# A change to a kernel

A Trainium2 kernel in raw Bass. Each change is traced through the code before it is run; then its result is given, and at the end why.

## The inputs

From the reference program:

~~~python
kernel_name = 'mk_decoder_postln_d1_seqx_r4_871be3'
~~~

The reference program's inputs, by name, type and shape:

~~~text
x: float32 [4, 1024, 256]
ctx_1024: float32 [4, 154, 256]
L0_attn_Wq: float32 [16, 256, 64]
L0_attn_Wk: float32 [16, 256, 64]
L0_attn_Wv: float32 [16, 256, 64]
L0_attn_Wp: float32 [1024, 256]
L0_attn_bp: float32 [256]
L0_xattn_conv_w: float32 [4, 256, 256]
L0_xattn_conv_b: float32 [256]
L0_ffn_Wg: float32 [256, 8]
L0_ffn_W1: float32 [8, 256, 1024]
L0_ffn_W2: float32 [8, 1024, 256]
~~~

## The kernel

This version passes the check below. Parts that the changes do not touch are left out, as marked.

~~~python
import concourse.bass as bass
from concourse import mybir
from contextlib import ExitStack
F32 = mybir.dt.float32
F32R = mybir.dt.float32r
ACT = mybir.ActivationFunctionType
ALU = mybir.AluOpType
AX = mybir.AxisListType
P = 128
BANK = 512
EARLY_BATCHES = 2
HILO = 2
QK_BITES = 4
V_BITES = 4
IT_BITES = 2 * QK_BITES + V_BITES
Q0, Q1, K0, K1 = range(QK_BITES)
BITE_SLOTS = ((1, 2, 3, 5), (1, 2, 3, 5, 6, 7, 9, 10))
def bites_to(pair, of_it):
    return IT_BITES * of_it + (QK_BITES if pair == 0 else IT_BITES)
def v_bites_to(of_it):
    return IT_BITES * of_it + QK_BITES + V_BITES
def wait(eng, sem, value):
    if isinstance(value, int) and value <= 0:
        return
    eng.wait_ge(sem, value)
def wait_then(eng, sem, value, passed):
    wait(eng, sem, value)
    if not isinstance(value, int):
        eng.sem_inc(passed, 1)
def build_constants(nc, ctx):
    ident = ctx.enter_context(nc.sbuf_tensor("ident", [P, P], F32))
    ident_zeroed = ctx.enter_context(nc.semaphore("ident_zeroed"))
    ident_ready = ctx.enter_context(nc.semaphore("ident_ready"))
    passed = ctx.enter_context(nc.semaphore("passed"))
    return ident, ident_zeroed, ident_ready, passed
def build_attention(nc, x, xT_parts, Wq, Wk, Wv, o_dram, const, xT, qk_hi, qk_lo, early):
    B, _, _, KC, N = xT_parts.shape
    H, D, E = Wq.shape
    TILES = N // P
    HP = TILES
    CH = BANK // P
    PAIR_T = 2 * TILES
    IT_T = 2 * PAIR_T
    ITS = B * H // 4
    PER_BATCH = H // 4
    NT = ITS * IT_T
    PAIRS = 2 * ITS
    SCALE = E ** -0.5
    CHUNKS = NT // CH
    T_PAIRS = TILES // 2
    GROUPS = B * T_PAIRS
    ASM = 12
    assert 2 * E == P and HP == 8 and SCALE == 0.125
    ident, ident_zeroed, ident_ready, _ = const
    FIRST_WORK = [("x^T", g) for g in range(T_PAIRS)] + [("bite", k) for k in range(QK_BITES)]
    rest = iter(range(T_PAIRS, GROUPS))
    FIRST_WORK += [("x^T", next(rest)) for _ in range(T_PAIRS)]
    for k in range(V_BITES):
        FIRST_WORK.append(("bite", QK_BITES + k))
        FIRST_WORK += [("x^T", next(rest)) for _ in range((GROUPS - 2 * T_PAIRS) // V_BITES)]
    with ExitStack() as ctx:
        def sb(name, shape, dt=F32):
            return ctx.enter_context(nc.sbuf_tensor(name, shape, dt))
        def sem(name):
            return ctx.enter_context(nc.semaphore(name))
        w_raw = sb("w_raw", [P, 2, KC, 2 * E])
        w_hi = sb("w_hi", [P, 2, KC, 2 * E], F32R)
        w_lo = sb("w_lo", [P, 2, KC, 2 * E], F32R)
        wv_raw = sb("wv_raw", [P, KC, 4 * E])
        wv_hi = sb("wv_hi", [P, KC, 4 * E], F32R)
        wv_lo = sb("wv_lo", [P, KC, 4 * E], F32R)
        q_st = sb("q_st", [P, 2, 2, N], F32R)
        k_hh = sb("k_hh", [P, 2, 2, N], F32R)
        k_ll = sb("k_ll", [P, 2, 2, N], F32R)
        v_st = sb("v_st", [P, 3, HP, 2, HILO, E], F32R)
        probs = sb("probs", [P, 2, N])
        pT_hi = sb("pT_hi", [P, 2, HP, BANK], F32R)
        pT_lo = sb("pT_lo", [P, 2, HP, BANK], F32R)
        oT = sb("oT", [P, 2, BANK])
        o_sum = sb("o_sum", [P, CH, E])
        o_out = sb("o_out", [P, 2, TILES, 2 * E])
        neg_max = sb("neg_max", [P, 4])
        row_sum = sb("row_sum", [P, IT_T])
        inv_sum = sb("inv_sum", [P, CH])
        scores = [ctx.enter_context(nc.psum_tensor(f"scores{i}", [P, N], F32)) for i in range(2)]
        pT_ps = [ctx.enter_context(nc.psum_tensor(f"pT_ps{i}", [P, CH, P], F32)) for i in range(2)]
        av_ps = ctx.enter_context(nc.psum_tensor("av_ps", [P, BANK], F32))
        misc_ps = ctx.enter_context(nc.psum_tensor("misc_ps", [P, BANK], F32))
        x_tok = [buf.rearrange("p (t d) -> p t d", d=D)
                 for buf in (probs[:, :, :].rearrange("p a n -> p (a n)"),
                             o_out[:, :, :, :].rearrange("p a t e -> p (a t e)"))]
        def xT_place(b):
            if b == 0:
                return xT[:, 0], xT[:, 1]
            if b == 3:
                return q_st[:, 1], k_hh[:, 1]
            both = (pT_lo[:, b - 1].rearrange("p m n -> p (m n)")
                    .rearrange("p (a k n) -> p a k n", a=HILO, k=KC))
            return both[:, 0], both[:, 1]
        FIRST_BANKS = (misc_ps, av_ps)
        xT_ps = [bank[:, 0:BANK].rearrange("p (k n) -> p k n", k=KC) for bank in scores]
        x_in = [sem(f"x_in{b}") for b in range(B)]
        x_half_in = sem("x_half_in")
        x_transposed = sem("x_transposed")
        xT_high_done = sem("xT_high_done")
# ... lines 106 to 114 left out
        xT_loaded = sem("xT_loaded")
        qk_laid = sem("qk_laid")
        scores_ready = sem("scores_ready")
        max_ready = sem("max_ready")
# ... lines 119 to 122 left out
        av_ready = sem("av_ready")
        oT_done = sem("oT_done")
        fold_ready = sem("fold_ready")
        fold_read = sem("fold_read")
        inv_done = sem("inv_done")
# ... lines 128 to 133 left out
        def run(eng, slot):
            for tt in range(IT_T):
                slot(0, tt)
            with eng.Fori(1, ITS - 1) as it:
                for tt in range(IT_T):
                    slot(it, tt)
            for tt in range(IT_T):
                slot(ITS - 1, tt)
            for tt in range(IT_T, IT_T + CH + 2):
                slot(ITS - 1, tt)
        def exists(it, tt, ahead=0):
            return not (isinstance(it, int) and it == ITS - 1 and tt + ahead >= IT_T)
        def bite_of(pair, u):
            return BITE_SLOTS[pair].index(u) if u in BITE_SLOTS[pair] else None
        def bites_before(it, pair, u):
            return bites_to(pair, it) + (V_BITES if pair == 0 else 0) + sum(x < u for x in BITE_SLOTS[pair])
        def v_view(bank):
            return bank[:, :].rearrange("p (m a h e) -> p a m h e", m=2, a=2, h=2)
        def v_part(k, part):
            mts = slice(2 * (k - QK_BITES), 2 * (k - QK_BITES) + 2)
            return v_st[:, 0:2, mts, :, part, :]
        @block.sync
        def _(sp):
            def load_w(g, head):
                wait_then(sp, w_split, g, const[3])
                for i, w in enumerate((Wq, Wk)):
                    for k in range(KC):
                        sp.dma_start(w_raw[:, i, k, :].rearrange("p (h e) -> p h e", h=2),
                                     w[bass.ds(head, 2), k * P:(k + 1) * P, :].rearrange("h d e -> d h e")
                                     ).then_inc(w_loaded, 16)
            def load_wv(it, head):
                wait_then(sp, wv_split, it, const[3])
                for k in range(KC):
                    sp.dma_start(wv_raw[:, k, :].rearrange("p (h e) -> p h e", h=4),
                                 Wv[bass.ds(head, 4), k * P:(k + 1) * P, :].rearrange("h d e -> d h e")
                                 ).then_inc(wv_loaded, 16)
            def move_v(it):
                wait_then(sp, bite_lo_done, v_bites_to(it), const[3])
                wait(sp, av_ready, 8 * it)
                sp.dma_start(v_st[:, 2].rearrange("p m h a e -> p (m h a e)").bitcast(F32),
                             v_st[:, 1].rearrange("p m h a e -> p (m h a e)").bitcast(F32)).then_inc(v_moved, 16)
            def load_xT(batch):
                sp.dma_start(xT[:, :, :, :].rearrange("p a k n -> p (a k n)").bitcast(F32),
                             xT_parts[bass.ds(batch, 1)].rearrange("b p a k n -> p (b a k n)")
                             ).then_inc(xT_loaded, 16)
            def lay_out(g, par, bites):
                wait_then(sp, bite_lo_done, bites, const[3])
                wait(sp, scores_ready, PAIR_T * (g - 1))
                lay_out_q(par)
                lay_out_k(par)
            lo, hi = slice(0, E), slice(E, P)
            def lay_out_q(par):
                for h in range(2):
                    rows = slice(h * E, (h + 1) * E)
                    for dst, src in ((q_st[lo, par, h], qk_hi[rows, 0]), (q_st[hi, par, h], qk_lo[rows, 0])):
                        sp.dma_start(dst.bitcast(F32), src.bitcast(F32)).then_inc(qk_laid, 16)
            def lay_out_k(par):
                for h in range(2):
                    rows = slice(h * E, (h + 1) * E)
                    for buf, src in ((k_hh, qk_hi[rows, 1]), (k_ll, qk_lo[rows, 1])):
                        for half in (lo, hi):
                            sp.dma_start(buf[half, par, h].bitcast(F32), src.bitcast(F32)).then_inc(qk_laid, 16)
            def store_o(g, par, batch, head):
                wait_then(sp, o_done, 4 * (g + 1), const[3])
                sp.dma_start(o_dram[bass.ds(batch, 1), :, bass.ds(head * E, 2 * E)]
                             .rearrange("b (t p) n -> p (b t) n", p=P), o_out[:, par]).then_inc(o_stored, 16)
            def step(it, s):
                g = 2 * it + s
                final = isinstance(it, int) and it == ITS - 1
                if not final:
                    nxt = it + 1
# ... lines 205 to 220 left out
            def store_xT(b):
                sp.wait_ge(xT_low_done, T_PAIRS * (b + 1))
                for part in range(HILO):
                    sp.dma_start(xT_parts[b, :, part], xT_place(b)[part].bitcast(F32)).then_inc(xT_stored[b], 16)
            def load_x(b):
                wait(sp, x_transposed, T_PAIRS * (b - 1))
                sp.dma_start(x_tok[b % 2], x[b].rearrange("(t p) d -> p t d", p=P)).then_inc(x_in[b], 16)
            half = TILES // 2
            x_rows = x[0].rearrange("(t p) d -> p t d", p=P)
            sp.dma_start(x_tok[0][:, 0:half], x_rows[:, 0:half]).then_inc(x_half_in, 16)
            load_w(0, 0)
            sp.dma_start(x_tok[0][:, half:], x_rows[:, half:]).then_inc(x_in[0], 16)
            load_wv(0, 0)
            load_x(1)
# ... lines 235 to 250 left out
            for s in range(2):
                step(ITS - 1, s)
            sp.wait_ge(qk_laid, 16 * ASM * PAIRS)
            early.load_wp(sp)
            sp.wait_ge(o_stored, 16 * (PAIRS - 1))
# ... lines 256 to 260 left out
        def _(pool):
            def split_w(g, read):
                wait(pool, w_loaded, 4 * 16 * (g + 1))
                wait_then(pool, bite_ready, read, const[3])
                pool.tensor_copy(w_hi[:, :, :, :], w_raw[:, :, :, :]).then_inc(w_split_hi, 1)
                wait(pool, w_split_hi, g + 1)
                pool.tensor_tensor(w_lo[:, :, :, :], w_raw[:, :, :, :], w_hi[:, :, :, :].bitcast(F32),
                                   ALU.subtract).then_inc(w_split, 1)
            def split_wv(it):
                wait(pool, wv_loaded, 2 * 16 * (it + 1))
                wait_then(pool, bite_ready, v_bites_to(it - 1), const[3])
                pool.tensor_copy(wv_hi[:, :, :], wv_raw[:, :, :]).then_inc(wv_split_hi, 1)
                wait(pool, wv_split_hi, it + 1)
                pool.tensor_tensor(wv_lo[:, :, :], wv_raw[:, :, :], wv_hi[:, :, :].bitcast(F32),
                                   ALU.subtract).then_inc(wv_split, 1)
            def step(it):
                split_w(2 * it + 2, bites_to(1, it))
                split_wv(it + 1)
                split_w(2 * it + 3, bites_to(0, it + 1))
            pool.memset(ident[:, :], 0.0).then_inc(ident_zeroed, 1)
            pool.wait_ge(ident_zeroed, 1)
            pool.affine_select(out=ident[:, :], in_=ident[:, :], compare_op=ALU.not_equal, fill=1.0,
                               base=0, pattern=[[-1, P]], channel_multiplier=1).then_inc(ident_ready, 1)
            split_w(0, 0)
# ... lines 285 to 291 left out
        def _(pe):
            def misc_free(folds, bites):
                wait(pe, fold_read, folds)
                wait(pe, bite_lo_done, bites)
            def bite(g, k, of_it, bank):
                if k < QK_BITES:
                    wait(pe, w_split, g + 1)
                    i, c = divmod(k, 2)
                    cols = slice(c * BANK, (c + 1) * BANK)
                    for n, (w, part) in enumerate(((w_hi, 0), (w_lo, 0), (w_hi, 1))):
                        for kc in range(KC):
                            last = pe.matmul(bank[:, :], w[:, i, kc, :], xT[:, part, kc, cols],
                                             start=(n == 0 and kc == 0), stop=(n == 2 and kc == KC - 1))
                else:
# ... lines 306 to 313 left out
                last.then_inc(bite_ready, 1)
            def score(it, tt):
                T = it * IT_T + tt
                pair, u = divmod(tt, PAIR_T)
                h, j = divmod(u, TILES)
                par = pair % 2
                if u == 0:
                    wait(pe, qk_laid, 16 * ASM * ((T // PAIR_T if isinstance(T, int) else 2 * it + pair) + 1))
                wait(pe, probs_ready, T - 1)
                q = q_st[:, par, h, j * P:(j + 1) * P]
                for c in range(N // BANK):
                    cols = slice(c * BANK, (c + 1) * BANK)
                    pe.matmul(scores[tt % 2][:, cols], q, k_hh[:, par, h, cols], start=True, stop=False)
                    last = pe.matmul(scores[tt % 2][:, cols], q, k_ll[:, par, h, cols], start=False, stop=True)
                last.then_inc(scores_ready, 1)
            def slot(it, tt):
                T = it * IT_T + tt
                pair, u = divmod(tt, PAIR_T)
                first = isinstance(it, int) and it == 0
                if exists(it, tt, 2):
                    score(it, tt + 2)
                if exists(it, tt):
                    wait(pe, probs_ready, T + 1)
                    for half in range(2):
                        wait(pe, pT_lo_done, 2 * T + half - 1)
                        for m in range(CH):
                            mt = half * CH + m
                            last = pe.transpose(pT_ps[half][:, m, :], probs[:, tt % 2, mt * P:(mt + 1) * P],
                                                ident[:, :])
                        last.then_inc(pT_ready, 1)
                if (not first or tt >= CH) and exists(it, tt, -CH):
                    c, part = it * (IT_T // CH) + tt // CH - 1, tt % CH
                    cpar, ch = (tt // CH - 1) % 2, (tt // CH - 1) % 8
                    vpar, h = divmod(ch // 2, 2)
                    if part == 0:
                        wait(pe, pT_lo_done, 2 * CH * (c + 1))
                        wait(pe, oT_done, c)
                        of_it, of_pair = divmod((tt // CH - 1) // 4, 2)
                        if of_pair == 0:
                            wait(pe, bite_lo_done, v_bites_to(it + of_it))
                        else:
                            wait(pe, v_moved, 16 * (it + of_it + 1))
                    for mt in (2 * part, 2 * part + 1):
                        v = v_st[:, 2 * vpar, mt, h].rearrange("p a e -> p (a e)")
                        pe.matmul(av_ps[:, :], v, pT_hi[:, cpar, mt, :], start=(mt == 0), stop=False)
                        last = pe.matmul(av_ps[:, :], v, pT_lo[:, cpar, mt, :], start=False, stop=(mt == HP - 1))
                    if part == CH - 1:
                        last.then_inc(av_ready, 1)
                folds = it * (IT_T // CH) + tt // CH - 1
                k = bite_of(pair, u) if pair < 2 else None
                if k is not None and exists(it, tt, PAIR_T):
                    wait(pe, xT_loaded, 16 * (it + pair))
                    misc_free(folds, bites_before(it, pair, u))
                    bite(2 * it + pair + 1, k, it + pair, misc_ps)
                if tt % CH == 0 and (not first or tt >= 2 * CH) and exists(it, tt, -2 * CH):
                    f = folds - 1
                    wait(pe, oT_done, f + 1)
                    if exists(it, tt, PAIR_T):
                        done = bites_before(it, pair, u)
                    else:
                        done = bites_to(1, it)
                    misc_free(f, done)
                    for m in range(CH):
                        last = pe.transpose(misc_ps[:, m * P:(m + 1) * P],
                                            oT[:, (tt // CH) % 2, m * P:(m + 1) * P], ident[:, :])
                    last.then_inc(fold_ready, 1)
            pe.wait_ge(ident_ready, 1)
            for kind, n in FIRST_WORK:
                if kind == "bite":
                    pe.wait_ge(xT_low_done, T_PAIRS)
                    wait(pe, bite_lo_done, n - 1)
                    bite(0, n, 0, FIRST_BANKS[n % 2])
                else:
                    b, i = divmod(n, T_PAIRS)
# ... lines 388 to 392 left out
                    for t in range(2):
                        for k in range(KC):
                            last = pe.transpose(xT_ps[n % 2][:, k, t * P:(t + 1) * P],
                                                x_tok[b % 2][:, 2 * i + t, k * P:(k + 1) * P], ident[:, :])
                    last.then_inc(x_transposed, 1)
            pe.wait_ge(xT_low_done, GROUPS)
# ... lines 399 to 402 left out
        def _(act):
            def bite_hi(g, k, of_it, before, bank):
                wait(act, bite_ready, before + 1)
                if k < QK_BITES:
                    i, c = divmod(k, 2)
                    wait(act, qk_laid, 16 * ASM * g)
                    act.activation(qk_hi[:, i, c * BANK:(c + 1) * BANK], bank[:, :], ACT.Copy,
                                   scale=SCALE if i == 0 else 1.0).then_inc(bite_hi_done, 1)
                else:
                    wait(act, av_ready, 8 * of_it - 4)
                    wait(act, v_moved, 16 * of_it)
                    act.activation(v_part(k, 0), v_view(bank), ACT.Copy).then_inc(bite_hi_done, 1)
            def exp(it, tt):
                T = it * IT_T + tt
                wait(act, max_ready, T + 1)
                wait(act, pT_ready, 2 * (T - 1))
                act.activation(probs[:, tt % 2, :], scores[tt % 2][:, :], ACT.Exp,
                               bias=neg_max[:, tt % 4:tt % 4 + 1],
                               accum_out=row_sum[:, tt % IT_T:tt % IT_T + 1]).then_inc(probs_ready, 1)
            def slot(it, tt):
                T = it * IT_T + tt
                pair, u = divmod(tt, PAIR_T)
                first = isinstance(it, int) and it == 0
                k = bite_of(pair, u - 1) if pair < 2 else None
                if k is not None and exists(it, tt, PAIR_T):
                    bite_hi(2 * it + pair + 1, k, it + pair, bites_before(it, pair, u - 1), misc_ps)
                if tt % CH == 0 and (not first or tt >= 2 * CH) and exists(it, tt, -2 * CH):
                    c = it * (IT_T // CH) + tt // CH - 2
                    wait(act, av_ready, c + 1)
                    wait(act, fold_ready, c - 1)
                    act.activation(oT[:, (tt // CH) % 2, :], av_ps[:, :], ACT.Copy).then_inc(oT_done, 1)
                if isinstance(it, int) and it == ITS - 1 and tt == IT_T - CH:
                    act.wait_ge(bite_ready, bites_to(1, it))
                    early.split_wp_high(act)
                if exists(it, tt, 1):
                    exp(it, tt + 1)
                if exists(it, tt):
                    c = it * (IT_T // CH) + tt // CH
                    if tt % CH == 0:
                        wait(act, av_ready, c - 1)
                    for half in range(2):
                        wait(act, pT_ready, 2 * T + half + 1)
                        act.activation(pT_hi[:, (tt // CH) % 2, half * CH:(half + 1) * CH,
                                             (tt % CH) * P:(tt % CH + 1) * P],
                                       pT_ps[half][:, :, :], ACT.Copy).then_inc(pT_hi_done, 1)
            for kind, n in FIRST_WORK:
                if kind == "bite":
                    bite_hi(0, n, 0, n, FIRST_BANKS[n % 2])
                else:
                    b, i = divmod(n, T_PAIRS)
                    act.wait_ge(x_transposed, n + 1)
                    act.activation(xT_place(b)[0][:, :, i * 2 * P:(i + 1) * 2 * P], xT_ps[n % 2], ACT.Copy
                                   ).then_inc(xT_high_done, 1)
            exp(0, 0)
            run(act, slot)
        @block.vector
        def _(dve):
            def bite_lo(k, before, bank):
                wait(dve, bite_hi_done, before + 1)
                if k < QK_BITES:
                    i, c = divmod(k, 2)
                    cols = slice(c * BANK, (c + 1) * BANK)
                    dve.scalar_tensor_tensor(out=qk_lo[:, i, cols], in0=bank[:, :],
                                             scalar=SCALE if i == 0 else 1.0, in1=qk_hi[:, i, cols].bitcast(F32),
                                             op0=ALU.mult, op1=ALU.subtract).then_inc(bite_lo_done, 1)
                else:
                    dve.tensor_tensor(v_part(k, 1), v_view(bank), v_part(k, 0).bitcast(F32), ALU.subtract
                                      ).then_inc(bite_lo_done, 1)
            def maximum(it, tt):
                T = it * IT_T + tt
                wait(dve, scores_ready, T + 1)
                dve.tensor_reduce(neg_max[:, tt % 4:tt % 4 + 1], scores[tt % 2][:, :], AX.X, ALU.max,
                                  negate=True).then_inc(max_ready, 1)
            def slot(it, tt):
                T = it * IT_T + tt
                pair, u = divmod(tt, PAIR_T)
                first = isinstance(it, int) and it == 0
                k = bite_of(pair, u - 1) if pair < 2 else None
                if k is not None and exists(it, tt, PAIR_T):
                    bite_lo(k, bites_before(it, pair, u - 1), misc_ps)
                if tt % CH == 1 and (not first or tt >= 2 * CH) and exists(it, tt, -2 * CH - 1):
                    ft = tt // CH - 2
                    f = it * (IT_T // CH) + ft
                    fpair, ch = divmod(ft % (IT_T // CH), 4)
                    h, half = divmod(ch, 2)
                    sums = (ft * CH) % IT_T
                    wait(dve, o_done, f)
                    dve.reciprocal(inv_sum[:, :], row_sum[:, sums:sums + CH]).then_inc(inv_done, 1)
                    wait(dve, fold_ready, f + 1)
                    dve.tensor_reduce(o_sum[:, :, :], misc_ps[:, :].rearrange("p (m a e) -> p m e a", m=CH, a=2),
                                      AX.X, ALU.add).then_inc(fold_read, 1)
                    wait(dve, inv_done, f + 1)
                    wait(dve, fold_read, f + 1)
                    if ch == 0:
                        wait(dve, o_stored, 16 * (2 * it + (ft // 4) - 1))
                    dve.tensor_tensor(o_out[:, fpair, half * CH:(half + 1) * CH, h * E:(h + 1) * E],
                                      o_sum[:, :, :], inv_sum[:, :].rearrange("p (m a) -> p m a", a=1)
                                      .broadcast_to([P, CH, E]), ALU.mult).then_inc(o_done, 1)
                if exists(it, tt, 2):
                    maximum(it, tt + 2)
                if exists(it, tt):
                    if first and tt in (0, CH):
                        dve.wait_ge(xT_stored[1 + tt // CH], 16 * HILO)
                    for half in range(2):
                        wait(dve, pT_hi_done, 2 * T + half + 1)
                        where = (slice(None), (tt // CH) % 2, slice(half * CH, (half + 1) * CH),
                                 slice((tt % CH) * P, (tt % CH + 1) * P))
                        dve.tensor_tensor(pT_lo[where], pT_ps[half][:, :, :], pT_hi[where].bitcast(F32),
                                          ALU.subtract).then_inc(pT_lo_done, 1)
            for kind, n in FIRST_WORK:
                if kind == "bite":
                    bite_lo(n, n, FIRST_BANKS[n % 2])
                else:
# ... lines 516 to 518 left out
                    dve.tensor_tensor(xT_place(b)[1][:, :, cols], xT_ps[n % 2],
                                      xT_place(b)[0][:, :, cols].bitcast(F32), ALU.subtract).then_inc(xT_low_done, 1)
            maximum(0, 0)
            maximum(0, 1)
            run(dve, slot)
class ForProjection:
    RING = 3
    TILES = 2
    def __init__(self, nc, ctx, xT, qk_hi, qk_lo, o_dram, Wp):
        HE, D = Wp.shape
        CC = HE // P
# ... lines 530 to 536 left out
        self.wp_in = ctx.enter_context(nc.semaphore("wp_in"))
        self.wp_hi_done = ctx.enter_context(nc.semaphore("wp_hi_done"))
        self.wp_split = ctx.enter_context(nc.semaphore("wp_split"))
        self.o_in = [ctx.enter_context(nc.semaphore(f"o_in{i}")) for i in range(self.RING)]
    def load_wp(self, sp):
        for h in range(2):
            sp.dma_start(self.wp_raw[h * (P // 2):(h + 1) * (P // 2), :, :], self.wp_rows[h]).then_inc(self.wp_in, 16)
    def load_o(self, sp, s):
        sp.dma_start(self.o_tok[s % self.RING], self.o_rows[s * P:(s + 1) * P, :]).then_inc(self.o_in[s % self.RING], 16)
    def split_wp_high(self, act):
        act.wait_ge(self.wp_in, 32)
        act.activation(self.wp_hi, self.wp_raw, ACT.Copy).then_inc(self.wp_hi_done, 1)
    def split_wp_low(self, pool):
        pool.wait_ge(self.wp_hi_done, 1)
        pool.tensor_tensor(self.wp_lo, self.wp_raw, self.wp_hi.bitcast(F32), ALU.subtract).then_inc(self.wp_split, 1)
class ExpertWeights:
    PIECES = 4
    def __init__(self, nc, ctx, W1, W2):
        _, D, HID = W1.shape
        self.W1, self.W2 = W1, W2
        shapes = ([P, D // P, HID], [P, HID // P, D])
        self.raw = [ctx.enter_context(nc.sbuf_tensor(f"w{i + 1}_raw", s, F32)) for i, s in enumerate(shapes)]
        self.high = [ctx.enter_context(nc.sbuf_tensor(f"w{i + 1}_hi", s, F32R)) for i, s in enumerate(shapes)]
        self.low = [ctx.enter_context(nc.sbuf_tensor(f"w{i + 1}_lo", s, F32R)) for i, s in enumerate(shapes)]
        self.loaded = [ctx.enter_context(nc.semaphore(f"w{i + 1}_in")) for i in range(2)]
        self.high_done = [ctx.enter_context(nc.semaphore(f"w{i + 1}_hi_done")) for i in range(2)]
        self.split = [ctx.enter_context(nc.semaphore(f"w{i + 1}_split")) for i in range(2)]
    def load(self, sp, i, e):
        W = (self.W1, self.W2)[i]
        sp.dma_start(self.raw[i][:, :, :], W[e].rearrange("(k p) n -> p k n", p=P)).then_inc(self.loaded[i], 16)
    def piece(self, w, j):
        flat = w[:, :, :].rearrange("p a b -> p (a b)")
        size = flat.shape[1] // self.PIECES
        return flat[:, j * size:(j + 1) * size]
    def split_high(self, act, i, e, j):
        act.wait_ge(self.loaded[i], 16 * (e + 1))
        act.activation(self.piece(self.high[i], j), self.piece(self.raw[i], j), ACT.Copy
                       ).then_inc(self.high_done[i], 1)
    def split_low(self, pool, i, e):
        for j in range(self.PIECES):
            pool.wait_ge(self.high_done[i], self.PIECES * e + j + 1)
            pool.tensor_tensor(self.piece(self.low[i], j), self.piece(self.raw[i], j),
                               self.piece(self.high[i], j).bitcast(F32), ALU.subtract).then_inc(self.split[i], 1)
    def wait_split(self, eng, i, e):
        eng.wait_ge(self.split[i], self.PIECES * (e + 1))
def build_project_route(nc, o_dram, x, bp, ctx_in, conv_w, conv_b, Wg, x2, send_to, xe_dram, late_sent, early,
                        weights, const):
    B, N, D = x.shape
    HE = o_dram.shape[2]
    CC = HE // P
    S = ctx_in.shape[1]
    RATE = conv_w.shape[0]
    TILES = B * N // P
    TB = N // P
    HALF = N // 2
    TC = (S - RATE) // RATE + 1
    KC = D // P
    EX = Wg.shape[1]
    CAP = N // EX
    HT = HALF // P
    CT, CP = divmod(HALF - TC, P)
    MT, MP = divmod(N - S, P)
    SC = S - P * (TB - 1 - MT)
    SM = S % P
    RING = early.RING
    LAG = 2
    STEADY = dict(move=3, old=3, comp=5, stats=5, norm=6,
                  x2T=7, logits=8, gates=11, counts=12, places=13)
    NEXT_TO_LAST = dict(move=3, old=3, comp=5, stats=5, norm=6,
                        x2T=7, logits=8, gates=12, counts=12, places=15)
    LAST = dict(old=2, comp=3, move=3, stats=5, norm=6,
                x2T=6, logits=6, gates=7, counts=7, places=8)
    SLOTS = TILES + LAST["places"] + 1
    SCHEDULE = [STEADY] * (B - 2) + [NEXT_TO_LAST, LAST]
    GROUP = {b: 2 for b in range(B - 1)}
    GROUP[B - 1] = 4
    assert CT == HT - 1 and MT == TB - 2 and CP + TC == P and SC + MP == P and S == P + SM and MP + SM == P
    ident, _, _, _ = const
    ID, GATE = D, D + 1
    with ExitStack() as ctx:
        def sb(name, shape, dt=F32):
            return ctx.enter_context(nc.sbuf_tensor(name, shape, dt))
        def psum(name, shape):
            return ctx.enter_context(nc.psum_tensor(name, shape, F32))
        def sem(name):
            return ctx.enter_context(nc.semaphore(name))
# ... lines 623 to 643 left out
        before = sb("before", [P, P])
        ones = sb("ones", [P, P])
        rank = sb("rank", [P, EX])
        lower = sb("lower", [P, EX, EX])
# ... lines 648 to 669 left out
        row = sb("row", [P, TB])
# ... lines 671 to 674 left out
        def old_ps(b):
            bank = oT_ps[0][:, 0:4] if b == B - 1 else wide_ps[:, :, :, :].rearrange("p a k n -> p (a k) n")
            return bank.rearrange("p a n -> p (a n)").rearrange("p (k n) -> p k n", k=KC)
        def comp_ps(b):
            bank = oT_ps[0][:, 4:6] if b == B - 1 else wide_ps[:, 0]
            return bank.rearrange("p k n -> p (k n)")
        def x2T_ps(b, i):
            if b == B - 1:
                return oT_ps[1 - i][:, :, :].rearrange("p (a k) n -> p a k n", k=KC)
            return wide_ps[:, :, :, :]
        def x2T_sb(b, i):
            first = GROUP[b] * i if b == B - 1 else 0
            return x2T[:, first:first + GROUP[b], :, :]
        def logits_ps(b):
            bank = y_ps[0] if b == B - 1 else thin_ps
            return bank[:, 0:TB * EX].rearrange("p (t e) -> p t e", t=TB)
        def total_ps(b):
            bank = y_ps[0] if b == B - 1 else thin_ps
            return bank[:, TB * EX:(TB + 1) * EX]
# ... lines 694 to 737 left out
        MOVES = 4
        NEW = 3
        CONSTS = 8
        def stages(s):
            found = []
            for b in range(B):
                for name, k in SCHEDULE[b].items():
                    groups = TB // GROUP[b] if name in ("x2T", "logits", "norm") else 1
                    i = s - TB * (b + 1) - k
                    if b == B - 1:
                        found += [(b, name, i) for i in range(groups) if s == TB * (b + 1) + k]
                    elif 0 <= i < groups:
                        found.append((b, name, i))
            return found
        def groups_before(b, i):
            return sum(TB // GROUP[c] for c in range(b)) + i
        @block.sync
        def _(sp):
            def load_o(s):
                wait(sp, oT_ready, s - RING + 1)
                sp.dma_start(o_tok[s % RING], early.o_rows[s * P:(s + 1) * P, :]).then_inc(o_in[s % RING], 16)
            def load_x(b):
                sp.dma_start(x1_b[:, b], x[b].rearrange("(t p) d -> p t d", p=P)).then_inc(x_in[b], 16)
            def load_new(b):
                sp.dma_start(x2_b[CP:P, b, CT, :], conv_b.rearrange("(a n) -> a n", a=1).broadcast_to([TC, D])
                             ).then_inc(new_in[b], 16)
                sp.dma_start(x2_b[MP:P, b, MT, :], ctx_in[b, 0:SC, :]).then_inc(new_in[b], 16)
                sp.dma_start(x2_b[:, b, TB - 1, :], ctx_in[b, SC:S, :]).then_inc(new_in[b], 16)
# ... lines 766 to 792 left out
        def _(pool):
# ... lines 794 to 797 left out
            def add_bias(b):
                pool.wait_ge(x_in[b], 16)
                pool.tensor_tensor(x1_b[:, b], x1_b[:, b], bias, ALU.add).then_inc(xb_done, 1)
            for b in range(2):
                add_bias(b)
                if b == 0:
                    pool.memset(old_T[:, :, :, :], 0.0).then_inc(old_cleared, 1)
                    pool.iota(rank[:, :], pattern=[[-1, EX]], base=EX, channel_multiplier=0,
                              allow_small_or_imprecise_dtypes=True).then_inc(consts_set, 1)
                    pool.iota(base[:, :, :], pattern=[[CAP, B], [B * CAP, EX]], base=0, channel_multiplier=0,
                              allow_small_or_imprecise_dtypes=True).then_inc(consts_set, 1)
                    pool.iota(x2[:, :, ID:ID + 1].bitcast(mybir.dt.uint32), pattern=[[P, TILES]], base=0,
                              channel_multiplier=1).then_inc(consts_set, 1)
# ... lines 811 to 838 left out
        def _(pe):
# ... lines 840 to 869 left out
            def products(b, name, i):
# ... lines 871 to 881 left out
                if name == "counts":
# ... lines 883 to 886 left out
                    pe.matmul(total_ps(b), ones[:, :], tiles_before[:, TB, :], start=True,
                              stop=True).then_inc(count_ready, 1)
            for s in range(SLOTS):
                if s < TILES:
# ... lines 891 to 917 left out
        def _(act):
            act.wait_ge(consts_set, 1)
            def stage(b, name, i):
# ... lines 921 to 928 left out
                if name == "x2T":
                    n = groups_before(b, i)
                    act.wait_ge(x2T_ready, n + 1)
                    wait(act, logits_ready, groups_before(b, 0) if b == B - 1 else n)
                    act.activation(x2T_sb(b, i), x2T_ps(b, i), ACT.Copy).then_inc(x2T_done, 1)
                if name == "gates":
                    act.wait_ge(shifted, b + 1)
                    act.activation(gates[:, :, :], logits[:, :, :], ACT.Exp).then_inc(exp_done, 1)
            for s in range(SLOTS):
                if s < TILES:
                    act.wait_ge(oT_ready, s + 1)
                    wait(act, y_ready, s - LAG)
                    act.activation(oT_hi[:, s % (LAG + 1)], oT_ps[s % 2][:, :, :], ACT.Copy).then_inc(oT_hi_done, 1)
                for b_name_i in stages(s):
                    stage(*b_name_i)
# ... lines 944 to 953 left out
                if 0 <= tile < TILES:
                    par = tile % 2
                    act.wait_ge(shift_done, tile + 1)
                    act.activation(x1[:, tile, :], x1[:, tile, :], ACT.Identity, scale=scale[:, par:par + 1],
                                   bias=shift[:, par:par + 1]).then_inc(x1_done, 1)
        @block.vector
        def _(dve):
            steps = [0]
            def step(ins):
                steps[0] += 1
                ins.then_inc(dve_step, 1)
                dve.wait_ge(dve_step, steps[0])
            def spread(a):
                return a[:, :].rearrange("p (t a) -> p t a", a=1).broadcast_to([P, TB, EX])
            def over_tokens(a):
                return a[:, :].rearrange("p (a e) -> p a e", a=1).broadcast_to([P, TB, EX])
            def place_old(b):
                dve.wait_ge(old_ready, b + 1)
                dve.wait_ge(old_cleared, 1)
                wait(dve, comp_ready, b)
                for kc in range(KC):
                    last = dve.tensor_copy(old_T[:, :, kc, CP:P],
                                           old_ps(b)[:, kc, 0:TC * RATE].rearrange("p (t r) -> p r t", r=RATE))
                last.then_inc(old_placed, 1)
# ... lines 978 to 1000 left out
            def norm(b):
                dve.wait_ge(root2_done, b + 1)
                step(dve.reciprocal(scale2[:, :], root2[:, :]))
                if b < B - 1:
                    dve.scalar_tensor_tensor(out=shift2[:, :], in0=moments2[:, :, 0], scalar=-1.0,
                                             in1=scale2[:, :], op0=ALU.mult, op1=ALU.mult).then_inc(shift2_done, 1)
                    return
                for t in range(TB):
                    dve.tensor_scalar(x2_b[:, b, t, :], x2_b[:, b, t, :], moments2[:, t, 0:1],
                                      scale2[:, t:t + 1], ALU.subtract, ALU.mult).then_inc(x2_done, 1)
# ... lines 1011 to 1066 left out
            for s in range(SLOTS):
# ... lines 1068 to 1076 left out
                if 0 <= before_it < TILES:
                    par = before_it % 2
                    dve.wait_ge(root_done, before_it + 1)
                    wait(dve, x1_done, before_it - 1)
                    dve.reciprocal(scale[:, par:par + 1], root[:, par:par + 1]).then_inc(scale_done, 1)
                for b, name, i in reversed(stages(s)):
                    if name in steps_of and i == 0:
# ... lines 1084 to 1094 left out
                if 0 <= tile < TILES:
                    par = tile % 2
                    dve.wait_ge(z_done, tile + 1)
                    dve.bn_stats(stats[:, par, :], x1[:, tile, :]).then_inc(stats_done, 1)
                    dve.wait_ge(stats_done, tile + 1)
                    wait(dve, shift_done, tile - 1)
                    dve.bn_aggr(moments[:, par, :], stats[:, par, :]).then_inc(moments_done, 1)
def build_experts(nc, weights, x2, send_to, xe_dram, late_sent, out, const):
    EX, D, HID = weights.W1.shape
    B, N, _ = out.shape
    KC = D // P
    HC = HID // P
    ROWL = xe_dram.shape[1]
    ID, GATE = D, D + 1
    R = B * N // EX
    RT = R // P
    TB = N // P
    PASSES = [(0, 0, EARLY_BATCHES), (0, EARLY_BATCHES, RT)] + [(e, 0, RT) for e in range(1, EX)]
    assert RT == B
    XE_RING = 3
    assert R == BANK
    ident = const[0]
    with ExitStack() as ctx:
        def sb(name, shape, dt=F32):
            return ctx.enter_context(nc.sbuf_tensor(name, shape, dt))
        def sem(name):
            return ctx.enter_context(nc.semaphore(name))
        def split_pair(name, shape):
            return sb(name + "_hi", shape, F32R), sb(name + "_lo", shape, F32R)
# ... lines 1124 to 1134 left out
        xeT_ps = ctx.enter_context(nc.psum_tensor("xeT_ps", [P, KC, R], F32))
        h_ps = [ctx.enter_context(nc.psum_tensor(f"h_ps{i}", [P, R], F32)) for i in range(2)]
        y_ps = [ctx.enter_context(nc.psum_tensor(f"y_ps{i}", [P, D], F32)) for i in range(RT)]
# ... lines 1138 to 1156 left out
        def wait_sent(eng, e):
            if e >= 0:
                eng.wait_ge(sent[e % 2], 16 * RT * (e // 2 + 1))
        out_rows = out.rearrange("b n d -> (b n) d")
        LAST = HC - 1
# ... lines 1162 to 1164 left out
            def load_xe(e, tiles, done):
                wait_sent(sp, e - XE_RING)
                rows = xe_dram[e * R + tiles[0] * P:e * R + tiles[1] * P, :]
                sp.dma_start(xe[:, e % XE_RING, tiles[0]:tiles[1]], rows.rearrange("(t p) d -> p t d", p=P)
                             ).then_inc(done, 16)
# ... lines 1170 to 1182 left out
            def split_w1(e):
                pool.wait_ge(h_ready, HC * (e + 1))
                weights.split_low(pool, 0, e)
            def split_w2(e):
                wait(pool, y_ready, RT * e)
                weights.split_low(pool, 1, e)
            def send(e):
                for t in range(RT):
                    pool.wait_ge(out_done, RT * e + t + 1)
                    token = xe[:, e % XE_RING, t, ID:ID + 1].bitcast(mybir.dt.uint32)
                    pool.indirect_dma_start(out=out_rows, out_offset=bass.IndirectOffsetOnAxis(ap=token, axis=0),
                                            in_=y[:, e % 2, t, :], in_offset=None).then_inc(sent[e % 2], 16)
# ... lines 1195 to 1210 left out
            def transpose_rows(p):
                e, t0, t1 = PASSES[p]
                if p == 0:
                    pe.wait_ge(xe_first_in, 16)
                else:
                    pe.wait_ge(xe_in[e % XE_RING], 16 * (e // XE_RING + 1))
                wait(pe, xeT_done, p)
                for k in range(KC):
                    for t in range(t0, t1):
                        last = pe.transpose(xeT_ps[:, k, t * P:(t + 1) * P], xe[:, e % XE_RING, t, k * P:(k + 1) * P],
                                            ident[:, :])
                last.then_inc(xeT_ready, 1)
# ... lines 1223 to 1251 left out
        def _(act):
            def split_w1(e):
                act.wait_ge(h_ready, HC * (e + 1))
                for j in range(weights.PIECES):
                    weights.split_high(act, 0, e, j)
            def split_w2(e, j):
                wait(act, y_ready, RT * e)
                weights.split_high(act, 1, e, j)
            def rows_high(p):
                e, t0, t1 = PASSES[p]
                rows = slice(t0 * P, t1 * P)
                act.wait_ge(xeT_ready, p + 1)
                if e > 0:
                    act.wait_ge(h_ready, HC * p)
                act.activation(xeT[0][:, :, rows], xeT_ps[:, :, rows], ACT.Copy).then_inc(xeT_hi_done, 1)
            def take_root(e):
                act.wait_ge(eps_set, 1)
                act.wait_ge(moments_done, RT * (e + 1))
                wait(act, scale_done, e - 1)
                act.activation(root[:, e % 2, :], moments[:, e % 2, :, 1], ACT.Sqrt, bias=eps[:, :]
                               ).then_inc(root_done, 1)
# ... lines 1273 to 1293 left out
        def _(dve):
            dve.memset(eps[:, :], 1e-5).then_inc(eps_set, 1)
            def rows_low(p):
                rows = slice(PASSES[p][1] * P, PASSES[p][2] * P)
                dve.wait_ge(xeT_hi_done, p + 1)
                dve.tensor_tensor(xeT[1][:, :, rows], xeT_ps[:, :, rows], xeT[0][:, :, rows].bitcast(F32),
                                  ALU.subtract).then_inc(xeT_done, 1)
            def add_rows(e):
                for t in range(RT):
# ... lines 1303 to 1305 left out
                    dve.scalar_tensor_tensor(out=y[:, e % 2, t, :], in0=y_ps[t][:, :], scalar=rows[:, GATE:GATE + 1],
                                             in1=rows[:, 0:D], op0=ALU.mult, op1=ALU.add).then_inc(z_done, 1)
                for t in range(RT):
                    dve.wait_ge(z_done, RT * e + t + 1)
# ... lines 1310 to 1314 left out
            def norm(e):
                dve.wait_ge(root_done, e + 1)
                dve.reciprocal(scale[:, e % 2, :], root[:, e % 2, :]).then_inc(scale_done, 1)
                dve.wait_ge(scale_done, e + 1)
                for t in range(RT):
                    dve.tensor_scalar(y[:, e % 2, t, :], y[:, e % 2, t, :], moments[:, e % 2, t, 0:1],
                                      scale[:, e % 2, t:t + 1], ALU.subtract, ALU.mult).then_inc(out_done, 1)
            rows_low(0)
            for p, (e, t0, t1) in enumerate(PASSES):
                rows = slice(t0 * P, t1 * P)
                wait(dve, y_ready, RT * e)
                for c in range(HC):
                    n = p * HC + c
                    dve.wait_ge(gelu_done, n + 1)
                    dve.tensor_copy(h[0][:, c, rows], h_act[:, n % 2, rows]).then_inc(h_hi_done, 1)
                    dve.wait_ge(h_hi_done, n + 1)
                    dve.tensor_tensor(h[1][:, c, rows], h_act[:, n % 2, rows], h[0][:, c, rows].bitcast(F32),
# ... lines 1332 to 1340 left out
def build(nc, x, ctx_in, Wq, Wk, Wv, Wp, bp, conv_w, conv_b, Wg, W1, W2, out):
    B, N, D = x.shape
    H, _, E = Wq.shape
    HID = W1.shape[2]
    TILES = B * N // P
    ROWL = D + 4
    xT_parts = nc.dram_tensor("xT_parts", [B, P, HILO, D // P, N], F32, kind="Internal").ap()
    o_dram = nc.dram_tensor("o_tokens", [B, N, H * E], F32, kind="Internal").ap()
    xe_dram = nc.dram_tensor("expert_rows", [B * N, ROWL], F32, kind="Internal").ap()
    with ExitStack() as ctx:
        const = build_constants(nc, ctx)
        xT = ctx.enter_context(nc.sbuf_tensor("xT", [P, HILO, D // P, N], F32R))
        qk_hi = ctx.enter_context(nc.sbuf_tensor("qk_hi", [P, 2, N], F32R))
        qk_lo = ctx.enter_context(nc.sbuf_tensor("qk_lo", [P, 2, N], F32R))
# ... lines 1355 to 1357 left out
        x2 = ctx.enter_context(nc.sbuf_tensor("x2", [P, TILES, ROWL], F32))
        send_to = ctx.enter_context(nc.sbuf_tensor("send_to", [P, TILES], mybir.dt.uint32))
        late_sent = ctx.enter_context(nc.semaphore("late_sent"))
# ... lines 1361 to 1363 left out
_INS = ['x', 'ctx_1024', 'L0_attn_Wq', 'L0_attn_Wk', 'L0_attn_Wv', 'L0_attn_Wp', 'L0_attn_bp',
        'L0_xattn_conv_w', 'L0_xattn_conv_b', 'L0_ffn_Wg', 'L0_ffn_W1', 'L0_ffn_W2']
def kernel(**inputs):
# ... lines 1367 to 1372 left out
    for name in _INS:
        a = _np.ascontiguousarray(inputs[name])
        arrays[f"in_{name}_dram"] = a
        args.append(nc.dram_tensor(f"in_{name}_dram", a.shape, _mybir.dt.from_np(a.dtype), kind="ExternalInput").ap())
    shape = inputs['x'].shape
    args.append(nc.dram_tensor("out_dram", shape, _mybir.dt.float32, kind="ExternalOutput").ap())
# ... lines 1379 to 1382 left out
~~~

## The check

Each version is built for the chip and then run in the instruction-level simulator with its race detector on. The run must end, and the outputs must be finite and agree with the reference within bounds. A version can fail by a data race, a semaphore race, a deadlock, NaN or inf, wrong values, a read of memory that it has not written, or a refusal by the build. The simulator fills memory that was never written with NaN and refuses most reads of bytes that still belong to an earlier tile.

## Change 1, to the kernel above

~~~diff
--- before.py
+++ after.py
@@ -49,7 +49,7 @@
     CHUNKS = NT // CH
     T_PAIRS = TILES // 2
     GROUPS = B * T_PAIRS
-    ASM = 12
+    ASM = 16
     assert 2 * E == P and HP == 8 and SCALE == 0.125
     ident, ident_zeroed, ident_ready, _ = const
     FIRST_WORK = [("x^T", g) for g in range(T_PAIRS)] + [("bite", k) for k in range(QK_BITES)]
@@ -70,13 +70,14 @@
         wv_hi = sb("wv_hi", [P, KC, 4 * E], F32R)
         wv_lo = sb("wv_lo", [P, KC, 4 * E], F32R)
         q_st = sb("q_st", [P, 2, 2, N], F32R)
+        q_sw = sb("q_sw", [P, 2, 2, N], F32R)
         k_hh = sb("k_hh", [P, 2, 2, N], F32R)
-        k_ll = sb("k_ll", [P, 2, 2, N], F32R)
+        k_ll = sb("k_ll", [P, 2, 2, BANK], F32R)
         v_st = sb("v_st", [P, 3, HP, 2, HILO, E], F32R)
         probs = sb("probs", [P, 2, N])
         pT_hi = sb("pT_hi", [P, 2, HP, BANK], F32R)
         pT_lo = sb("pT_lo", [P, 2, HP, BANK], F32R)
-        oT = sb("oT", [P, 2, BANK])
+        oT = sb("oT", [P, BANK])
         o_sum = sb("o_sum", [P, CH, E])
         o_out = sb("o_out", [P, 2, TILES, 2 * E])
         neg_max = sb("neg_max", [P, 4])
@@ -185,14 +186,16 @@
             def lay_out_q(par):
                 for h in range(2):
                     rows = slice(h * E, (h + 1) * E)
-                    for dst, src in ((q_st[lo, par, h], qk_hi[rows, 0]), (q_st[hi, par, h], qk_lo[rows, 0])):
+                    for dst, src in ((q_st[lo, par, h], qk_hi[rows, 0]), (q_st[hi, par, h], qk_lo[rows, 0]),
+                                     (q_sw[lo, par, h], qk_lo[rows, 0]), (q_sw[hi, par, h], qk_hi[rows, 0])):
                         sp.dma_start(dst.bitcast(F32), src.bitcast(F32)).then_inc(qk_laid, 16)
             def lay_out_k(par):
                 for h in range(2):
                     rows = slice(h * E, (h + 1) * E)
-                    for buf, src in ((k_hh, qk_hi[rows, 1]), (k_ll, qk_lo[rows, 1])):
-                        for half in (lo, hi):
-                            sp.dma_start(buf[half, par, h].bitcast(F32), src.bitcast(F32)).then_inc(qk_laid, 16)
+                    for half, cols in ((lo, slice(0, BANK)), (hi, slice(BANK, N))):
+                        sp.dma_start(k_hh[half, par, h].bitcast(F32), qk_hi[rows, 1].bitcast(F32)).then_inc(qk_laid, 16)
+                        sp.dma_start(k_ll[half, par, h].bitcast(F32), qk_lo[rows, 1, cols].bitcast(F32)
+                                     ).then_inc(qk_laid, 16)
             def store_o(g, par, batch, head):
                 wait_then(sp, o_done, 4 * (g + 1), const[3])
                 sp.dma_start(o_dram[bass.ds(batch, 1), :, bass.ds(head * E, 2 * E)]
@@ -320,11 +323,16 @@
                 if u == 0:
                     wait(pe, qk_laid, 16 * ASM * ((T // PAIR_T if isinstance(T, int) else 2 * it + pair) + 1))
                 wait(pe, probs_ready, T - 1)
-                q = q_st[:, par, h, j * P:(j + 1) * P]
-                for c in range(N // BANK):
-                    cols = slice(c * BANK, (c + 1) * BANK)
-                    pe.matmul(scores[tt % 2][:, cols], q, k_hh[:, par, h, cols], start=True, stop=False)
-                    last = pe.matmul(scores[tt % 2][:, cols], q, k_ll[:, par, h, cols], start=False, stop=True)
+                rows = slice(j * P, (j + 1) * P)
+                lower, upper = slice(0, E), slice(E, P)
+                c0, c1 = slice(0, BANK), slice(BANK, N)
+                out = scores[tt % 2]
+                pe.matmul(out[:, c0], q_st[lower, par, h, rows], k_hh[lower, par, h, c0], start=True, stop=False)
+                pe.matmul(out[:, c1], q_sw[upper, par, h, rows], k_hh[upper, par, h, c1], start=True, stop=False)
+                pe.matmul(out[:, c0], q_st[lower, par, h, rows], k_ll[lower, par, h, :], start=False, stop=False)
+                pe.matmul(out[:, c1], q_sw[upper, par, h, rows], k_ll[upper, par, h, :], start=False, stop=False)
+                pe.matmul(out[:, c1], q_sw[lower, par, h, rows], k_hh[lower, par, h, c1], start=False, stop=True)
+                last = pe.matmul(out[:, c0], q_st[upper, par, h, rows], k_hh[upper, par, h, c0], start=False, stop=True)
                 last.then_inc(scores_ready, 1)
             def slot(it, tt):
                 T = it * IT_T + tt
@@ -375,7 +383,7 @@
                     misc_free(f, done)
                     for m in range(CH):
                         last = pe.transpose(misc_ps[:, m * P:(m + 1) * P],
-                                            oT[:, (tt // CH) % 2, m * P:(m + 1) * P], ident[:, :])
+                                            oT[:, m * P:(m + 1) * P], ident[:, :])
                     last.then_inc(fold_ready, 1)
             pe.wait_ge(ident_ready, 1)
             for kind, n in FIRST_WORK:
@@ -429,8 +437,8 @@
                 if tt % CH == 0 and (not first or tt >= 2 * CH) and exists(it, tt, -2 * CH):
                     c = it * (IT_T // CH) + tt // CH - 2
                     wait(act, av_ready, c + 1)
-                    wait(act, fold_ready, c - 1)
-                    act.activation(oT[:, (tt // CH) % 2, :], av_ps[:, :], ACT.Copy).then_inc(oT_done, 1)
+                    wait(act, fold_ready, c)
+                    act.activation(oT[:, :], av_ps[:, :], ACT.Copy).then_inc(oT_done, 1)
                 if isinstance(it, int) and it == ITS - 1 and tt == IT_T - CH:
                     act.wait_ge(bite_ready, bites_to(1, it))
                     early.split_wp_high(act)
~~~

### Trace

**Step 1, the diff in order.**
- `ASM` 12 → 16: every `qk_laid` target built from it.
- New `q_sw` [P,2,2,N] F32R; `k_ll` last dimension 1024 → 512; `oT` loses its two-slot dimension.
- `lay_out_q`: two more DMAs per head, into `q_sw`.
- `lay_out_k`: `k_hh` as before; `k_ll` holds columns 0..511 in partitions 0..63 and 512..1023 in 64..127.
- `score`: four 128-row matmuls become six 64-row ones over the two banks of `scores[tt % 2]`.
- PE fold reads the single `oT`; ACT writes it after `fold_ready >= c` instead of `c - 1`.

**Step 2, DMA count.** `lay_out_q` issues 4 per head, 8 in all. `lay_out_k` issues 2 halves × 2 buffers × 2 heads = 8. The sum of 16 equals `ASM`. PE waits `16 * ASM * (g + 1)`: 256 for pair 0, 512 for pair 1. ACT's `bite_hi` waits `16 * ASM * g` before overwriting `qk_hi`, so every layout DMA for earlier pairs has landed. `qk_lo` is rewritten by DVE after `bite_hi_done`, behind that ACT wait. The counts agree. Some callers in `step` and the SP prologue are left out; the printed `lay_out` calls both helpers.

**Step 3, shapes and first writes.** `q_st[lo, par, h]` is [64,1024], and so is `qk_lo[rows, 0]`. `k_ll[half, par, h]` is [64,512], and `qk_lo[rows, 1, cols]` is [64,512] for both column slices. All bytes of `q_sw` and `k_ll` for a parity are written before `qk_laid` reaches its target. `xT_place(3)` borrows `q_st[:, 1]` and `k_hh[:, 1]`, neither of which is new or resized. No uninitialised read appears.

**Step 4, space.** `xT_ps` views 512 columns as KC blocks of 256, giving KC = 2. Bytes per partition before:
- `ident` 512, `xT` 16384, `qk_hi` and `qk_lo` 8192;
- the three `w` 6144 and the three `wv` 6144;
- `q_st`, `k_hh`, `k_ll` 49152; `v_st` 24576; `probs` 8192; `pT` pair 65536;
- `oT` 4096, `o_sum` 1024, `o_out` 8192, small ones 160.

That corrects to `qk_hi` and `qk_lo` at 8192 each, 16384 together, and a total of 206496. The change adds 16384 and removes 8192 and 2048, giving 212640. The Trainium skill's SBUF page puts usable space at about 208 KiB, about 212,800 bytes, so about 200 remain. `ForProjection` receives `xT`, `qk_hi` and `qk_lo`, and its loads wait on their last readers, which suggests views; its `__init__` is partly left out. The sum fits narrowly and gives no refusal from printed lines.

**Step 5, arithmetic.** Head 0, columns 0..511: `q_st[lower]` is q_hi, times `k_hh[lower]` gives hi·hi; times `k_ll[lower]` gives hi·lo for columns 0..511; `q_st[upper]` is q_lo, times `k_hh[upper]` gives lo·hi. Columns 512..1023: `q_sw[upper]` is q_hi, times `k_hh[upper]` and `k_ll[upper]` (columns 512..1023); `q_sw[lower]` is q_lo, times `k_hh[lower]`. Only lo·lo is dropped, a product of two remainders. The right terms meet in each bank.

**Step 6, accumulation flags and reuse.** Bank c0 gets start, middle, stop; bank c1 likewise. Each `start=True` clears only its own bank, so the interleave does not clear the other group. Operand pairs share start partitions 0 or 64, which the TensorE page lists as legal tile positions. Layout reuse waits `scores_ready` at `PAIR_T * (g - 1)`; for g = 2 that is 16, all of pair 0's scores. The TensorE page says matmuls complete in program order even across tiles, so the increment on the sixth covers all six reads.

**Step 7, single `oT`.** First write: it 0, tt 8, c = 0, no fold wait. PE folds f = 0 in slot 8 after `oT_done >= 1`. At tt 12, c = 1, ACT waits `fold_ready >= 1`, so fold 0 has finished reading before the overwrite. In a middle trip with it = 1, tt = 0, c = 6: ACT waits 6, met by fold 5, which PE issues in the slot four earlier. Last: tt 36 of the final trip waits for the fold of tt 32.

Could this lock? PE slot tt needs `oT_done` for the AV part, which needs ACT slot tt, which needs PE slot tt − 4. That fold needs `fold_read` for its predecessor, issued by DVE in slot tt − 7. The chain only runs backwards in time.

**Step 8, row tiles and banks.** The six matmuls are:
1. lower rows → c0
2. upper rows → c1
3. lower → c0
4. upper → c1
5. lower → c1
6. upper → c0

Is every pair on one bank from different row tiles ordered? Pairs 1/2 and 3/4 use different banks, as intended. Matmul 4 writes c1 from rows 64..127, and matmul 5 writes c1 from rows 0..63 immediately afterwards, with no wait between them.

Does PE queue order close it? The TensorE page gives program-order starts and ends, but also says different row tiles run concurrently, about 4 ns apart. Matmul 5's rows become free when 3 ends; 4 started after 3 and may still be streaming. Queue order therefore does not separate 4's last writes from 5's first. The PSUM page says different row tiles may not access one bank at the same time, that software must synchronise them, and that such an overlap raises `PSUM_COLLISION`. No semaphore exists inside `score`.

Pair 3/6 on c0 is safer: 6 needs rows 64..127, freed when 4 ends, and 3 ends no later than 4. The old code used all 128 rows in every matmul, so it had no such pair. The exposed pair recurs for every tile of every pair.

**Step 9, weighing.** Counts, layout, terms, flags, `oT` and space close. The one open place is matmul 4 against matmul 5 on bank c1: two accesses from different row tiles with nothing but queue order between them. Whether the race detector models row tiles is not shown, so a pass remains quite possible. The fault the code exposes is a PSUM bank conflict, expected at the first scores tile; a refusal for space is the lesser risk.

Verdict before the run: it fails with a data race (chance of passing: 47 in 100).

### Result

The version failed with a data race.

~~~text
PsumBankConflict: PSUM bank conflict (core 0): PE WRITE(scores0) and the earlier PE WRITE(scores0) both use PSUM bank 1, partitions 0-31, and nothing orders them: the earlier instruction is PE instruction #140 and engine PE is only synchronized with PE instructions through #136. PSUM collision: two Tensor Engine matmuls from different row tiles (stationary operands at SBUF partitions 64 and 0, tiling mode 64x128) write the same PSUM bank quadrant (partitions 0-127 and 0-127) without ordering. The PE array runs different row tiles of one tiling mode concurrently; on trn2 this is NRT error 1004 (PSUM_COLLISION) at 4 or more fp32 columns per matmul and silently wrong sums at 1-2 columns.
Prior Instruction I-640 :  PE Matmult out=[dt.float32@scores0_set+512:[[1024, 128], [1, 512]]] in=[dt.float32r@k_ll_set+131072:[[2048, 64], [1, 512]], dt.float32r@q_sw_set+262144:[[4096, 64], [1, 128]]] start_tensor_calc=False stop_tensor_calc=False tile_size=(64, 128) tile_position=(64, 0) 
Current Instruction I-641 :  PE Matmult out=[dt.float32@scores0_set+512:[[1024, 128], [1, 512]]] in=[dt.float32r@k_hh_set+512:[[4096, 64], [1, 512]], dt.float32r@q_sw_set:[[4096, 64], [1, 128]]] start_tensor_calc=False stop_tensor_calc=True tile_size=(64, 128) tile_position=(0, 0) 
~~~

## Trying a fix

Step 8 found it: I-640 (#140) is matmul 4, rows 64, and I-641 is matmul 5, rows 0, both in bank 1 of `scores0`; PE is synchronized only through #136. Pair 3/6 on c0 has the same slip. Each bank needs one row tile; the layout already permits that.

~~~diff
--- before.py
+++ after.py
@@ -332,6 +332,6 @@
                 pe.matmul(out[:, c0], q_st[lower, par, h, rows], k_ll[lower, par, h, :], start=False, stop=False)
                 pe.matmul(out[:, c1], q_sw[upper, par, h, rows], k_ll[upper, par, h, :], start=False, stop=False)
-                pe.matmul(out[:, c1], q_sw[lower, par, h, rows], k_hh[lower, par, h, c1], start=False, stop=True)
-                last = pe.matmul(out[:, c0], q_st[upper, par, h, rows], k_hh[upper, par, h, c0], start=False, stop=True)
+                pe.matmul(out[:, c0], q_sw[lower, par, h, rows], k_hh[lower, par, h, c0], start=False, stop=True)
+                last = pe.matmul(out[:, c1], q_st[upper, par, h, rows], k_hh[upper, par, h, c1], start=False, stop=True)
                 last.then_inc(scores_ready, 1)
             def slot(it, tt):
~~~

Matmuls 1, 3, 5 now write c0 from rows 0..63 and 2, 4, 6 write c1 from rows 64..127, in every score tile, so no bank sees two row tiles. `q_sw[lower]` and `q_st[upper]` both hold q_lo, so each bank still gets hi·hi, hi·lo and lo·hi. Counts and space are unchanged. What remains is a later fault hidden by the early stop, such as in the single `oT` or the left-out layout calls; that seems unlikely. Chance of passing: 88 in 100.

The patched version passed the check.

The pass confirms that giving each bank one row tile removes the reported conflict; the patched version was not run on a chip. The patch cures the fault and adds no wait, and no printed part of the change is lost. The try's "Each bank needs one row tile" is stricter than the rule: a semaphore wait between the row tiles would also order them, and one row tile per bank needs no such wait. The 3/6 pair on c0 was mended in the same run, so it was not tested alone. `lay_out_k` still fills both column halves of `k_hh`, half of which `score` no longer reads.

## Why change 1 failed

The deciding rule, in the message and in the Trainium skill's PSUM page, is that different row tiles may not access one bank at the same time, and that software must order them; queue order does not. The earlier `score` used all 128 rows in each matmul, so it had no row tiles. The fault is real on the chip: the PSUM page records error 1004 for matmuls this wide.

The trace in hindsight. Step 8 decided it with matmul 4 against matmul 5 on c1. Its account of when matmul 5's rows become free was a guess, and so was the one that made pair 3/6 safer: that pair also had nothing but queue order, so Step 9's "The one open place" is false. Its "No semaphore exists inside `score`" is true only between the six matmuls: `score` opens with waits on `qk_laid` and `probs_ready`, and its last matmul increments `scores_ready`.

Step 7 is incomplete where it says that ACT slot tt "needs PE slot tt − 4". That is only the `fold_ready` wait. `wait(act, av_ready, c + 1)` also needs PE slot tt − 1, since at tt 8 chunk 0's last part is in slot 7. The chain still runs backwards.

Step 4 rested on the left-out `__init__`; its total recounts to 212640, and the patched version, which keeps the same buffers, passed, so the space doubt closes. Step 9's doubt whether the detector models row tiles is settled: it does.

To carry over. When full-height matmuls are split into row tiles, list for each PSUM bank quadrant the stationary start partitions that write it; if matmuls from different row tiles of one tiling mode meet there, TensorE queue order does not separate them.
